# Opening-phase schedule of the two-layer graph kernel: order of pieces, steps and statistics, and per-block forming of the held sums on GpSimd

A Trainium2 kernel in raw Bass, reviewed for correctness before it was run.

## The reference

~~~python
import numpy as np
import jax
import jax.numpy as jnp
def _softmax(x, axis=-1):
    return jax.nn.softmax(x, axis=axis)
def _gelu(x):
    return jax.nn.gelu(x, approximate=True)
def _silu(x):
    return jax.nn.silu(x)
def _sigmoid(x):
    return jax.nn.sigmoid(x)
def _layernorm(x, axis=-1, eps=1e-05):
    m = jnp.mean(x, axis=axis, keepdims=True)
    v = jnp.var(x, axis=axis, keepdims=True)
    return (x - m) / jnp.sqrt(v + eps)
def _scatter_add(tgt, idx, src, axis=0):
    return tgt.at[idx].add(src)
def _segment_sum(src, seg, n):
    return jax.ops.segment_sum(src, seg, n)
kernel_name = 'mk_adj_preln_d2_adj_r2_9ce8bd'
def setup_inputs(seed: int=0):
    np.random.seed(seed)
    _w = jnp.asarray
    def _rec_inputs():
        import jax
        import jax.numpy as jnp
        _gk = jax.random.key(seed)
        x = 7.22e-05 + 1 * jax.random.normal(jax.random.fold_in(_gk, 1), (2048, 512), jnp.float32)
        _a = jax.random.bernoulli(jax.random.fold_in(_gk, 2), 0.00390625, (2048, 2048))
        _a = jnp.logical_or(_a, jnp.swapaxes(_a, -1, -2))
        _a = jnp.logical_or(_a, jnp.eye(2048, dtype=bool))
        _af = _a.astype(jnp.float32)
        _d = jnp.maximum(_af.sum(-1), 1.0) ** (-0.5)
        _af = _af * _d[..., :, None] * _d[..., None, :]
        adj = _af
        return (x, adj)
    x, adj = _rec_inputs()
    def _L0_gnn_setup():
        import jax, jax.numpy as jnp
        import numpy as np
        N = 4096
        D = 512
        def adjacent_mat(adj):
            adj = adj + jnp.eye(adj.shape[0], dtype=adj.dtype)
            deg = jnp.sum(adj, axis=1)
            dinv = jnp.where(deg > 0, deg ** (-0.5), 0.0).astype(adj.dtype)
            return dinv[:, None] * adj * dinv[None, :]
        key = jax.random.key(seed)
        k1, k2 = jax.random.split(key)
        x = jax.random.normal(k1, (N, D), dtype=jnp.float32)
        Coefficient2 = 1e-08 * jnp.ones((N, N), dtype=jnp.float32)
        A = jax.random.uniform(k2, (N, N), dtype=jnp.float32)
        return {'x': x, 'Coefficient2': Coefficient2, 'A': A}
    _L0_gnn_all = _L0_gnn_setup()
    _L0_gnn_in = {k: v for k, v in _L0_gnn_all.items() if k in ()}
    del _L0_gnn_all
    def _L1_gnn_setup():
        import jax, jax.numpy as jnp
        import numpy as np
        NBITS = 4
        N_NODES = 4096
        IN_F = 512
        OUT_F = 512
        def _act_quant(x, alpha, b):
            n = float(2 ** b - 1)
            xd = x / alpha
            xc = jnp.minimum(xd, 1.0)
            xq = jnp.round(xc * n) / n
            return xq * alpha
        def _weight_quant(w, alpha, b):
            n = float(2 ** b - 1)
            wd = w / alpha
            wc = jnp.clip(wd, -1.0, 1.0)
            wq = jnp.round(jnp.abs(wc) * n) / n * jnp.sign(wc)
            return wq * alpha
        key = jax.random.key(seed)
        k1, k2, k3 = jax.random.split(key, 3)
        stdv = 1.0 / np.sqrt(OUT_F)
        inp = {'input': jax.random.uniform(k1, (N_NODES, IN_F), dtype=jnp.float32), 'adj': jax.random.uniform(k2, (N_NODES, N_NODES), dtype=jnp.float32), 'adj_scaling_factor': jnp.float32(2.0), 'weight': jax.random.uniform(k3, (IN_F, OUT_F), minval=-stdv, maxval=stdv, dtype=jnp.float32), 'wgt_alpha': jnp.float32(3.0), 'act_alpha': jnp.float32(1.0), 'act_alpha2': jnp.float32(1.0)}
        return inp
    _L1_gnn_all = _L1_gnn_setup()
    _L1_gnn_in = {k: v for k, v in _L1_gnn_all.items() if k in ('adj_scaling_factor', 'weight', 'wgt_alpha', 'act_alpha', 'act_alpha2')}
    del _L1_gnn_all
    return {'x': x, 'adj': adj, 'L1_gnn_adj_scaling_factor': _L1_gnn_in['adj_scaling_factor'], 'L1_gnn_weight': _L1_gnn_in['weight'], 'L1_gnn_wgt_alpha': _L1_gnn_in['wgt_alpha'], 'L1_gnn_act_alpha': _L1_gnn_in['act_alpha'], 'L1_gnn_act_alpha2': _L1_gnn_in['act_alpha2']}
def reference(x, adj, L1_gnn_adj_scaling_factor, L1_gnn_weight, L1_gnn_wgt_alpha, L1_gnn_act_alpha, L1_gnn_act_alpha2):
    import jax
    import jax.numpy as jnp
    def _L0_gnn_ref(x, Coefficient2, A):
        import jax, jax.numpy as jnp
        import numpy as np
        N = 4096
        D = 512
        def adjacent_mat(adj):
            adj = adj + jnp.eye(adj.shape[0], dtype=adj.dtype)
            deg = jnp.sum(adj, axis=1)
            dinv = jnp.where(deg > 0, deg ** (-0.5), 0.0).astype(adj.dtype)
            return dinv[:, None] * adj * dinv[None, :]
        A_c = jax.lax.stop_gradient(A)
        adj = adjacent_mat((A_c + A_c.T) * 0.5)
        y = Coefficient2 @ adj
        y = y @ x
        return y
    def _L1_gnn_ref(input, adj, adj_scaling_factor, weight, wgt_alpha, act_alpha, act_alpha2):
        import jax, jax.numpy as jnp
        import numpy as np
        NBITS = 4
        N_NODES = 4096
        IN_F = 512
        OUT_F = 512
        def _act_quant(x, alpha, b):
            n = float(2 ** b - 1)
            xd = x / alpha
            xc = jnp.minimum(xd, 1.0)
            xq = jnp.round(xc * n) / n
            return xq * alpha
        def _weight_quant(w, alpha, b):
            n = float(2 ** b - 1)
            wd = w / alpha
            wc = jnp.clip(wd, -1.0, 1.0)
            wq = jnp.round(jnp.abs(wc) * n) / n * jnp.sign(wc)
            return wq * alpha
        bit = NBITS
        wb = bit - 1
        mean = jax.lax.stop_gradient(jnp.mean(weight))
        std = jax.lax.stop_gradient(jnp.std(weight, ddof=1))
        w_norm = (weight - mean) / std
        weight_q = _weight_quant(w_norm, wgt_alpha, wb)
        x = _act_quant(input, act_alpha, bit)
        wgt_delta = wgt_alpha / (2 ** (bit - 1) - 1)
        act_delta = act_alpha / (2 ** bit - 1)
        support = jnp.matmul(x / act_delta, weight_q / wgt_delta)
        support = support * act_delta * wgt_delta
        support = jax.nn.relu(support)
        support_q = _act_quant(support, act_alpha2, bit)
        support_delta = act_alpha2 / (2 ** bit - 1)
        output = jnp.matmul(adj / adj_scaling_factor, support_q / support_delta)
        return output * adj_scaling_factor * support_delta
    h = jnp.maximum(_layernorm(x, axis=-1), 0.0)
    x = x + _L0_gnn_ref(h, adj, adj)
    h = jnp.maximum(_layernorm(x, axis=-1), 0.0)
    x = x + _L1_gnn_ref(h, adj, L1_gnn_adj_scaling_factor, L1_gnn_weight, L1_gnn_wgt_alpha, L1_gnn_act_alpha, L1_gnn_act_alpha2)
    return x
_drawn_inputs = setup_inputs
def setup_inputs(seed=0):
    import zlib
    import numpy as np
    out = dict(_drawn_inputs(seed))
    spreads = {}
    factors = {}
    for name, (base, spread) in spreads.items():
        noise = np.random.default_rng([zlib.crc32(name.encode()), seed]).standard_normal(out[name].shape)
        drawn = base * np.exp(spread * noise) if base else spread * noise
        out[name] = jnp.asarray(drawn.astype(out[name].dtype))
    for name, factor in factors.items():
        out[name] = (out[name] * factor).astype(out[name].dtype)
    return out
~~~

## The kernel before

This version passed the check below.

~~~python
from contextlib import ExitStack
import concourse.bass as bass
from concourse import mybir
ALU = mybir.AluOpType
ACT = mybir.ActivationFunctionType
AX_X = mybir.AxisListType.X
F32 = mybir.dt.float32
F32R = mybir.dt.float32r
BF16 = mybir.dt.bfloat16
P = 128
GROUP = 4
RING = 2
A_STAGE = 3
STAGE = 4
LN_EPS = 1e-5
ACT_LEVELS = 15.0
WGT_LEVELS = 7.0
ROUND = 12582912.0
FREE = 1
TINY = 2.0 ** -100
def chain_plans(starts):
    plans = {"act": {}, "dve": {}, "pe": {}}
    for j, s in enumerate(starts):
        for eng, parts in (("dve", ((s, 0), (s + 2, 1), (s + 4, 2), (s + 7, 3))),
                           ("act", ((s + 1, 0), (s + 3, 1), (s + 5, 2), (s + 6, 3))),
                           ("pe", ((s + 3, 2), (s + 4, 3)))):
            for k, part in parts:
                plans[eng].setdefault(k, []).append((j, part))
    return plans
def wait_for(eng, sem, value):
    if isinstance(value, int) and value <= 0:
        return
    eng.wait_ge(sem, value)
def gnn_layers_kernel(
    nc: bass.Bass,
    x: bass.AP,
    adj: bass.AP,
    weight: bass.AP,
    params: bass.AP,
    out: bass.AP,
):
    N, D = x.shape
    NB = N // P
    NG = NB // GROUP
    DC = D // P
    GC = GROUP * P
    STEPS = NG * NB
    assert N % (P * GROUP) == 0 and D == 512 and NB == NG * GROUP and DC == GROUP
    u_dram = nc.dram_tensor("u_scratch", [N, D], F32).ap()
    x1_dram = nc.dram_tensor("x1_scratch", [N, D], F32).ap()
    adj_rows = adj.rearrange("(k p) n -> p k n", p=P)
    x_rows = x.rearrange("(k p) d -> p k d", p=P)
    u_rows = u_dram.rearrange("(k p) d -> p k d", p=P)
    x1_rows = x1_dram.rearrange("(k p) d -> p k d", p=P)
    out_rows = out.rearrange("(k p) d -> p k d", p=P)
    w_rows = weight.rearrange("(c p) n -> p c n", p=P)
    plans = chain_plans([1, 3, 5, 8])
    last_plans = chain_plans([1, 3, 5, 7])
    SHELLS = [1, 2, 3, 0]
    PIECES = []
    HELD = []
    for at, t in enumerate(SHELLS):
        PIECES.append((t, t))
        for c in SHELLS[at + 1:]:
            PIECES += [(c, t), (t, c)]
        HELD.append(len(PIECES) - 1)
    FIRST_K = [t * GROUP + r for t in SHELLS for r in range(GROUP)]
    X_BEFORE = {2: 0, 7: 1, 11: 2, 13: 3}
    PE_OPENING = ([("piece", n) for n in range(8)]
                  + [("step", 0), ("piece", 8), ("step", 1), ("piece", 9), ("piece", 10), ("step", 2),
                     ("piece", 11), ("step", 3), ("piece", 12), ("step", 4), ("piece", 13), ("step", 5),
                     ("piece", 14), ("step", 6), ("piece", 15)] + [("step", n) for n in range(7, NB)])
    STATS_AFTER = {3: 0, 9: 1, 12: 2, 14: 3}
    OPENING = []
    for what, n in PE_OPENING:
        if what == "piece":
            OPENING.append((what, n))
            if n in HELD:
                OPENING.append(("degree", HELD.index(n)))
            if n in STATS_AFTER:
                OPENING.append(("stats", STATS_AFTER[n]))
        else:
            if n == 0:
                OPENING.append((what, 0))
            if n + 1 < NB:
                OPENING.append((what, n + 1))
    assert len(PIECES) == NG * NG and NG == 4
    LINKS_CHAINS = 7 * GROUP
    with ExitStack() as ctx:
        def sb(name, shape, dt, where=ctx):
            return where.enter_context(nc.sbuf_tensor(name, shape, dt))
        def pb(name, shape, dt):
            return ctx.enter_context(nc.psum_tensor(name, shape, dt))
        def sem(name):
            return ctx.enter_context(nc.semaphore(name))
        adjT = sb("adjT", [P, NB, N], F32)
        with ExitStack() as left:
            vec = sb("vec", [P, NB, D], F32, left)
        sq_wide = sb("sq_wide", [P, NB, D], F32R)
        with ExitStack() as before_wq:
            ones = sb("ones", [P, P], F32, before_wq)
        wq = sb("wq", [P, DC, D], BF16)
        ident16 = sb("ident16", [P, P], BF16)
        par = sb("par", [P, 4], F32)
        ipar = sb("ipar", [P, 4], F32)
        delta = sb("delta", [P, 4], F32)
        levels = sb("levels", [P, 2], F32)
        kappa = sb("kappa", [P, 1], F32)
        dinv = sb("dinv", [P, NB], F32)
        stats = sb("stats", [P, GROUP, 6], F32)
        mv = sb("mv", [P, GROUP, 2], F32)
        var_ = sb("var_", [P, NB], F32)
        root = sb("root", [P, NB], F32)
        rs = sb("rs", [P, NB], F32)
        newton = sb("newton", [P, NB], F32)
        nbias = sb("nbias", [P, GROUP], F32)
        gscale = sb("gscale", [P, NB], F32)
        gbias = sb("gbias", [P, NB], F32)
        wst = sb("wst", [P, 2 * DC + 2], F32)
        rowpart = sb("rowpart", [P, NG, NB], F32)
        colpart = sb("colpart", [P, NG * NB], F32)
        rowsum = sb("rowsum", [P, NB], F32)
        colsum = sb("colsum", [P, NB], F32)
        deg = sb("deg", [P, NB], F32)
        halves = sb("halves", [P, 4 * RING, D], F32R)
        hi, lo, vhi, vlo = (halves[:, i * RING:(i + 1) * RING, :] for i in range(4))
        hi_wide, lo_wide = (halves[:, i * 2 * RING:(i + 1) * 2 * RING, :] for i in range(2))
        with ExitStack() as early:
            a_stage = sb("a_stage", [P, A_STAGE, GROUP, GC], F32, early)
            ident32 = sb("ident32", [P, P], F32, early)
        rows = sb("rows", [P, GROUP, D], F32)
        h2q = sb("h2q", [P, D], BF16)
        h2qT = sb("h2qT", [P, DC, P], BF16)
        with ExitStack() as first:
            b_stage = sb("b_stage", [P, STAGE, GC], F32, first)
            w_sb = sb("w_sb", [P, DC, D], F32, first)
        sq = sb("sq", [P, NB, D], BF16)
        acc = pb("acc", [P, GROUP, D], F32)
        bank = [pb(f"bank{i}", [P, GC], F32) for i in range(GROUP)]
        sup = bank[0]
        t16 = bank[1][:, :].bitcast(BF16)
        vhi32 = vhi.bitcast(F32)
        def step(phase, q, k):
            return phase * STEPS + q * NB + k
        def held(n):
            r = n % GROUP
            if n < 2 * GROUP:
                return adjT[:, r, 0:GC]
            return a_stage[:, HELD[n // GROUP] % A_STAGE, r, :]
        def slots(phase, q, k):
            n = step(phase, q, k)
            if phase < 2:
                return hi[:, k % RING, :], lo[:, k % RING, :], n - RING + 1
            free = n - 2 * RING + 1
            if isinstance(q, int):
                free = max(free, min(n - RING + 1, 2 * STEPS))
            return hi_wide[:, k % (2 * RING), :], lo_wide[:, k % (2 * RING), :], free
        params_loaded = sem("params_loaded")
        w_loaded = sem("w_loaded")
        x_loaded = [sem(f"x_loaded{i}") for i in range(NG)]
        a_loaded = [sem(f"a_loaded{i}") for i in range(A_STAGE)]
        ident_made = sem("ident_made")
        ident_zeroed = sem("ident_zeroed")
        ones_made = sem("ones_made")
        a_rowsummed = sem("a_rowsummed")
        bank_filled = [sem(f"bank_filled{i}") for i in range(GROUP)]
        bank_drained = [sem(f"bank_drained{i}") for i in range(GROUP)]
        w_stat = sem("w_stat")
        w_total = sem("w_total")
        w_mean = sem("w_mean")
        var_made = sem("var_made")
        root_made = sem("root_made")
        norm_made = sem("norm_made")
        g_made = sem("g_made")
        wq_made = sem("wq_made")
        link_sem = sem("link_sem")
        b_loaded = [sem(f"b_loaded{i}") for i in range(STAGE)]
        b_formed = sem("b_formed")
        hi_made = sem("hi_made")
        lo_made = sem("lo_made")
        vhi_made = sem("vhi_made")
        vlo_made = sem("vlo_made")
        steps_done = sem("steps_done")
        acc_ready = sem("acc_ready")
        acc_drained = sem("acc_drained")
        u_made = sem("u_made")
        u_stored = sem("u_stored")
        u_loaded = [sem(f"u_loaded{i}") for i in range(NG)]
        xr_loaded = [sem(f"xr_loaded{i}") for i in range(GROUP)]
        x1_stored = [sem(f"x1_stored{i}") for i in range(GROUP)]
        x1_loaded = [sem(f"x1_loaded{i}") for i in range(GROUP)]
        out_stored = [sem(f"out_stored{i}") for i in range(GROUP)]
        h2_made = sem("h2_made")
        h2q_made = sem("h2q_made")
        h2qT_ready = sem("h2qT_ready")
        h2qT_made = sem("h2qT_made")
        sup_ready = sem("sup_ready")
        sup_made = sem("sup_made")
        sq_widened_act = sem("sq_widened_act")
        sq_widened_dve = sem("sq_widened_dve")
        sq_made = sem("sq_made")
        root_weights = NG + 1
        root_block = root_weights + 1
        block = ctx.enter_context(nc.Block())
        @block.sync
        def _(sp):
            sp.sem_inc(u_stored, FREE * 16)
            for n, (rg, cg) in enumerate(PIECES):
                if n in X_BEFORE:
                    group_rows = slice(SHELLS[X_BEFORE[n]] * GROUP, (SHELLS[X_BEFORE[n]] + 1) * GROUP)
                    sp.dma_start(vec[:, group_rows, :], x_rows[:, group_rows, :]
                                 ).then_inc(x_loaded[X_BEFORE[n]], 16)
                before = n - A_STAGE
                wait_for(sp, bank_filled[GROUP - 1], before + 1)
                wait_for(sp, a_rowsummed, before + 1)
                if before in HELD:
                    sp.wait_ge(b_formed, GROUP * (HELD.index(before) + 1))
                sp.dma_start(a_stage[:, n % A_STAGE, :, :],
                             adj_rows[:, rg * GROUP:(rg + 1) * GROUP, cg * GC:(cg + 1) * GC]
                             ).then_inc(a_loaded[n % A_STAGE], 16)
            sp.wait_ge(bank_filled[GROUP - 1], len(PIECES) - 1)
            sp.wait_ge(a_rowsummed, len(PIECES) - 1)
            def load_b(q):
                for k in range(NB):
                    sp.wait_ge(hi_made, step(0, q, k) - STAGE + 1)
                    sp.wait_ge(lo_made, step(0, q, k) - STAGE + 1)
                    sp.dma_start(b_stage[:, k % STAGE, :],
                                 adj_rows[:, k, bass.ds(q * GC, GC)]).then_inc(b_loaded[k % STAGE], 16)
                    if k == 7:
                        store_u(q - 1)
            def store_u(q):
                sp.wait_ge(u_made, GROUP * (q + 1))
                sp.dma_start(u_rows[:, bass.ds(q * GROUP, GROUP), :], rows[:, :, :]).then_inc(u_stored, 16)
            with sp.Fori(1, NG) as q:
                load_b(q)
            sp.dma_start(w_sb[:, :, :], w_rows).then_inc(w_loaded, 16)
            for g in range(NG - 1):
                sp.wait_ge(vlo_made, step(0, NG - 1, GROUP * (g + 1)))
                sp.wait_ge(vhi_made, step(0, NG - 1, GROUP * (g + 1)))
                if g == 0:
                    sp.wait_ge(u_stored, 16 * (FREE + NG - 1))
                sp.dma_start(vec[:, g * GROUP:(g + 1) * GROUP, :],
                             u_rows[:, g * GROUP:(g + 1) * GROUP, :]).then_inc(u_loaded[g], 16)
            store_u(NG - 1)
            sp.wait_ge(u_stored, 16 * (FREE + NG))
            sp.wait_ge(vlo_made, STEPS)
            sp.wait_ge(vhi_made, STEPS)
            sp.dma_start(vec[:, NB - GROUP:NB, :], u_rows[:, NB - GROUP:NB, :]).then_inc(u_loaded[NG - 1], 16)
            for j in range(GROUP):
                sp.dma_start(rows[:, j, :], x_rows[:, j, :]).then_inc(xr_loaded[j], 16)
            def store_x1(q):
                for j in range(GROUP):
                    sp.wait_ge(acc_drained, GROUP * (NG + q) + j + 1)
                    sp.dma_start(x1_rows[:, bass.ds(q * GROUP + j, 1), :], rows[:, j:j + 1, :]
                                 ).then_inc(x1_stored[j], 16)
            with sp.Fori(1, NG) as q:
                store_x1(q - 1)
                for j in range(GROUP):
                    sp.wait_ge(sq_made, GROUP * (q - 1) + j + 1)
                    sp.dma_start(rows[:, j:j + 1, :], x_rows[:, bass.ds(q * GROUP + j, 1), :]
                                 ).then_inc(xr_loaded[j], 16)
            store_x1(NG - 1)
            for j in range(GROUP):
                sp.wait_ge(sq_made, GROUP * (NG - 1) + j + 1)
                sp.wait_ge(x1_stored[j], 16 * NG)
                sp.dma_start(rows[:, j, :], x1_rows[:, j, :]).then_inc(x1_loaded[j], 16)
            def store_out(q):
                for j in range(GROUP):
                    sp.wait_ge(acc_drained, GROUP * (2 * NG + q) + j + 1)
                    sp.dma_start(out_rows[:, bass.ds(q * GROUP + j, 1), :], rows[:, j:j + 1, :]
                                 ).then_inc(out_stored[j], 16)
            with sp.Fori(1, NG) as q:
                store_out(q - 1)
                for j in range(GROUP):
                    sp.wait_ge(out_stored[j], 16 * q)
                    sp.dma_start(rows[:, j:j + 1, :], x1_rows[:, bass.ds(q * GROUP + j, 1), :]
                                 ).then_inc(x1_loaded[j], 16)
            store_out(NG - 1)
            for j in range(GROUP):
                sp.wait_ge(out_stored[j], 16 * NG)
        @block.gpsimd
        def _(pool):
            nc.gpsimd.memset(ident32[:, :], 0.0).then_inc(ident_zeroed, 1)
            nc.gpsimd.memset(ident16[:, :], 0.0).then_inc(ident_zeroed, 1)
            nc.gpsimd.memset(ones[:, :], 1.0).then_inc(ones_made, 1)
            pool.wait_ge(ident_zeroed, 2)
            for m in (ident32, ident16):
                nc.gpsimd.affine_select(out=m[:, :], in_=m[:, :], compare_op=ALU.not_equal, fill=1.0,
                                        base=0, pattern=[[-1, P]], channel_multiplier=1
                                        ).then_inc(ident_made, 1)
            def split_step(n, s, k):
                pool.wait_ge(vhi_made, n + 1)
                wait_for(pool, steps_done, n - RING + 1)
                nc.gpsimd.tensor_tensor(vlo[:, s % RING, :], vec[:, k, :], vhi32[:, s % RING, :],
                                        ALU.subtract).then_inc(vlo_made, 1)
            def split_low(phase, q):
                for k in range(NB):
                    split_step(step(phase, q, k), k, k)
            def form_held(shell):
                piece, t = HELD[shell], SHELLS[shell]
                pool.wait_ge(a_loaded[piece % A_STAGE], 16 * (piece // A_STAGE + 1))
                if shell > 1:
                    pool.wait_ge(a_rowsummed, piece + 1)
                    pool.wait_ge(bank_filled[GROUP - 1], piece + 1)
                for kk in range(GROUP):
                    pool.wait_ge(bank_drained[kk], piece if shell < NG - 1 else piece + 1)
                if shell == 1:
                    pool.wait_ge(hi_made, GROUP)
                    pool.wait_ge(lo_made, GROUP)
                for r in range(GROUP):
                    nc.gpsimd.tensor_tensor(held(shell * GROUP + r), a_stage[:, piece % A_STAGE, r, :],
                                            adjT[:, t * GROUP + r, 0:GC], ALU.add).then_inc(b_formed, 1)
            for what, n in OPENING:
                if what == "degree":
                    form_held(n)
                elif what == "step":
                    split_step(n, n, FIRST_K[n])
            with pool.Fori(1, NG) as q:
                split_low(0, q)
            for phase in range(1, 2):
                split_low(phase, 0)
                with pool.Fori(1, NG) as q:
                    split_low(phase, q)
            pool.wait_ge(lo_made, 2 * STEPS)
            for k in range(NB):
                hi_slot, lo_slot, free = slots(2, 0, k)
                pool.wait_ge(hi_made, step(2, 0, k) + 1)
                pool.wait_ge(steps_done, free)
                nc.gpsimd.tensor_tensor(lo_slot, adjT[:, k, 0:GC], hi_slot.bitcast(F32), ALU.subtract
                                        ).then_inc(lo_made, 1)
        @block.scalar
        def _(act):
            act.sem_inc(h2qT_made, FREE)
            act.sem_inc(sup_made, FREE)
            act.dma_start(par[:, :], params[:, :]).then_inc(params_loaded, 16)
            def take_root(count, width):
                act.wait_ge(var_made, count)
                nc.scalar.activation(root[:, 0:width], var_[:, 0:width], ACT.Sqrt).then_inc(root_made, 1)
            def drain_piece(n):
                rg, cg = PIECES[n]
                if n == len(PIECES) - 1:
                    act.wait_ge(lo_made, 2 * GROUP)
                for kk in range(GROUP):
                    kb = cg * GROUP + kk
                    act.wait_ge(bank_filled[kk], n + 1)
                    nc.scalar.activation(adjT[:, kb, rg * GC:(rg + 1) * GC], bank[kk][:, :], ACT.Copy,
                                         accum_out=colpart[:, rg * NB + kb:rg * NB + kb + 1]
                                         ).then_inc(bank_drained[kk], 1)
            def split_first(n):
                wait_for(act, steps_done, n - RING + 1)
                if n % GROUP == 0:
                    act.wait_ge(norm_made, n // GROUP + 1)
                k = FIRST_K[n]
                nc.scalar.activation(vec[:, k, :], vec[:, k, :], ACT.Relu, bias=gbias[:, k:k + 1],
                                     scale=gscale[:, k:k + 1]).then_inc(g_made, 1)
                act.wait_ge(g_made, n + 1)
                nc.scalar.activation(vhi[:, n % RING, :], vec[:, FIRST_K[n], :], ACT.Copy
                                     ).then_inc(vhi_made, 1)
                act.wait_ge(b_formed, n + 1)
                nc.scalar.activation(hi[:, n % RING, :], held(n), ACT.Copy).then_inc(hi_made, 1)
            for what, n in OPENING:
                if what == "piece":
                    drain_piece(n)
                elif what == "degree":
                    take_root(n + 1, 2 * GROUP)
                elif what == "step":
                    split_first(n)
            def split_high(phase, q, k):
                n = step(phase, q, k)
                hi_slot, _, free = slots(phase, q, k)
                wait_for(act, steps_done, free)
                if phase < 2:
                    if phase == 1 and isinstance(q, int) and k % GROUP == 0:
                        act.wait_ge(u_loaded[k // GROUP], 16)
                    nc.scalar.activation(vhi[:, k % RING, :], vec[:, k, :], ACT.Copy).then_inc(vhi_made, 1)
                if phase == 0:
                    act.wait_ge(b_formed, n + 1)
                    piece = b_stage[:, k % STAGE, :]
                else:
                    piece = adjT[:, k, bass.ds(q * GC, GC)]
                nc.scalar.activation(hi_slot, piece, ACT.Copy).then_inc(hi_made, 1)
            def weight_sums(k):
                if k < DC:
                    if k == 0:
                        act.wait_ge(w_loaded, 16)
                    wait_for(act, w_stat, k)
                    nc.scalar.activation(bank[3][:, :], w_sb[:, k, :], ACT.Copy,
                                         accum_out=wst[:, k:k + 1]).then_inc(w_stat, 1)
                elif 6 <= k < 6 + DC:
                    if k == 6:
                        act.wait_ge(w_mean, 1)
                    act.wait_ge(w_stat, DC + k - 6)
                    nc.scalar.activation(bank[3][:, :], w_sb[:, k - 6, :], ACT.Square,
                                         bias=wst[:, 2 * DC:2 * DC + 1],
                                         accum_out=wst[:, DC + k - 6:DC + k - 5]).then_inc(w_stat, 1)
                elif k == 11:
                    take_root(root_weights, 1)
            def widen(k):
                if k == 0:
                    act.wait_ge(vlo_made, 2 * STEPS)
                act.wait_ge(sq_made, k + 1)
                nc.scalar.activation(sq_wide[:, k, :], sq[:, k, :], ACT.Copy).then_inc(sq_widened_act, 1)
            def chain(g, j, part):
                i = g * GROUP + j
                if part == 0:
                    take_root(root_block + i, 1)
                elif part == 1:
                    act.wait_ge(norm_made, NG + 1 + i)
                    act.wait_ge(x1_stored[j], 16 * (g + 1))
                    nc.scalar.activation(rows[:, j, :], rows[:, j, :], ACT.Relu, bias=nbias[:, 0:1],
                                         scale=rs[:, 0:1]).then_inc(h2_made, 1)
                elif part == 2:
                    act.wait_ge(h2qT_ready, i + FREE + 1)
                    act.wait_ge(sup_ready, i + FREE)
                    nc.scalar.activation(h2qT[:, :, :], t16[:, 0:D].rearrange("p (c r) -> p c r", c=DC),
                                         ACT.Copy).then_inc(h2qT_made, 1)
                else:
                    act.wait_ge(sup_ready, i + FREE + 1)
                    nc.scalar.activation(rows[:, j, :], sup[:, :], ACT.Relu, scale=delta[:, 2:3]
                                         ).then_inc(sup_made, 1)
            def group(phase, q, plan, g=None):
                for k in range(NB):
                    if phase == 2 and isinstance(q, int) and k < NB // 2:
                        widen(k)
                    split_high(phase, q, k)
                    if phase == 1 and isinstance(q, int):
                        weight_sums(k)
                    for j, part in plan.get(k, ()):
                        chain(g, j, part)
            with act.Fori(1, NG) as q:
                group(0, q, {})
            group(1, 0, {})
            with act.Fori(1, NG) as q:
                group(1, q, plans["act"], q - 1)
            group(2, 0, last_plans["act"], NG - 1)
            with act.Fori(1, NG) as q:
                group(2, q, {})
        @block.vector
        def _(dve):
            links = [0, 0]
            rounds = [0]
            def link(ins):
                links[1] += 1
                ins.then_inc(link_sem, 1)
                dve.wait_ge(link_sem, rounds[0] + links[0] + links[1])
            def links_close(times, per=None):
                assert per is None or links[1] == per, links
                links[0] += links[1] * times
                links[1] = 0
                rounds[0] = 0
            def rsqrt(width, requests):
                v, y, a = var_[:, 0:width], rs[:, 0:width], newton[:, 0:width]
                dve.wait_ge(root_made, requests)
                link(nc.vector.reciprocal(y, root[:, 0:width]))
                if width == 1:
                    link(nc.vector.scalar_tensor_tensor(out=a, in0=y, scalar=v, in1=y,
                                                        op0=ALU.mult, op1=ALU.mult))
                else:
                    link(nc.vector.tensor_tensor(a, y, v, ALU.mult))
                    link(nc.vector.tensor_tensor(a, a, y, ALU.mult))
                link(nc.vector.tensor_scalar(a, a, -0.5, 1.5, ALU.mult, ALU.add))
                link(nc.vector.tensor_tensor(y, y, a, ALU.mult))
            dve.wait_ge(params_loaded, 16)
            link(nc.vector.reciprocal(ipar[:, :], par[:, :]))
            link(nc.vector.tensor_scalar(delta[:, 0:1], par[:, 2:3], 1.0 / ACT_LEVELS, None, ALU.mult))
            link(nc.vector.tensor_scalar(delta[:, 1:2], par[:, 1:2], 1.0 / WGT_LEVELS, None, ALU.mult))
            link(nc.vector.tensor_tensor(delta[:, 2:3], delta[:, 0:1], delta[:, 1:2], ALU.mult))
            link(nc.vector.tensor_scalar(delta[:, 3:4], par[:, 3:4], 1.0 / ACT_LEVELS, None, ALU.mult))
            link(nc.vector.tensor_tensor(kappa[:, :], par[:, 0:1], ipar[:, 0:1], ALU.mult))
            link(nc.vector.tensor_tensor(kappa[:, :], kappa[:, :], delta[:, 3:4], ALU.mult))
            link(nc.vector.tensor_scalar(levels[:, :], ipar[:, 2:4], ACT_LEVELS, None, ALU.mult))
            links_close(1)
            def sum_piece(n):
                rg, cg = PIECES[n]
                dve.wait_ge(a_loaded[n % A_STAGE], 16 * (n // A_STAGE + 1))
                nc.vector.tensor_reduce(out=rowpart[:, cg, rg * GROUP:(rg + 1) * GROUP],
                                        in_=a_stage[:, n % A_STAGE, :, :], op=ALU.add, axis=AX_X
                                        ).then_inc(a_rowsummed, 1)
            def statistics(shell):
                dve.wait_ge(x_loaded[shell], 16)
                for j in range(GROUP):
                    ins = nc.vector.bn_stats(out=stats[:, j, :], in_=vec[:, SHELLS[shell] * GROUP + j, :])
                link(ins)
                for j in range(GROUP):
                    ins = nc.vector.bn_aggr(out=mv[:, j, :], in_=stats[:, j, :])
                link(ins)
                link(nc.vector.tensor_scalar(var_[:, 0:GROUP], mv[:, :, 1], LN_EPS, None, ALU.add))
            def degrees(shell):
                blocks = slice(SHELLS[shell] * GROUP, (SHELLS[shell] + 1) * GROUP)
                deg_t = deg[:, blocks]
                dve.wait_ge(a_rowsummed, HELD[shell] + 1)
                for b in range(GROUP):
                    dve.wait_ge(bank_drained[b], HELD[shell] + 1)
                link(nc.vector.tensor_reduce(out=rowsum[:, blocks], in_=rowpart[:, :, blocks]
                                             .rearrange("p c b -> p b c"), op=ALU.add, axis=AX_X))
                link(nc.vector.tensor_reduce(out=colsum[:, blocks],
                                             in_=colpart[:, :].rearrange("p (c b) -> p b c", c=NG)[:, blocks, :],
                                             op=ALU.add, axis=AX_X))
                link(nc.vector.tensor_tensor(deg_t, rowsum[:, blocks], colsum[:, blocks], ALU.add))
                link(nc.vector.tensor_scalar(deg_t, deg_t, 0.5, 1.0, ALU.mult, ALU.add))
                nc.vector.tensor_scalar(var_[:, GROUP:2 * GROUP], deg_t, TINY, None, ALU.max
                                        ).then_inc(var_made, 1)
                rsqrt(2 * GROUP, shell + 1)
                link(nc.vector.scalar_tensor_tensor(out=dinv[:, blocks], in0=deg_t, scalar=0.0,
                                                    in1=rs[:, GROUP:2 * GROUP], op0=ALU.is_gt, op1=ALU.mult))
                link(nc.vector.tensor_tensor(gscale[:, blocks], rs[:, 0:GROUP], dinv[:, blocks], ALU.mult))
                nc.vector.scalar_tensor_tensor(out=gbias[:, blocks], in0=mv[:, :, 0], scalar=-1.0,
                                               in1=gscale[:, blocks], op0=ALU.mult, op1=ALU.mult
                                               ).then_inc(norm_made, 1)
            def split_first(n):
                dve.wait_ge(hi_made, n + 1)
                wait_for(dve, steps_done, n - RING + 1)
                nc.vector.tensor_tensor(lo[:, n % RING, :], held(n), hi[:, n % RING, :].bitcast(F32),
                                        ALU.subtract).then_inc(lo_made, 1)
            for what, n in OPENING:
                if what == "piece":
                    for m in ([n] if n < 9 else [9, 10] if n == 9 else [n + 1] if n + 1 < len(PIECES) else []):
                        sum_piece(m)
                elif what == "degree":
                    degrees(n)
                elif what == "stats":
                    statistics(n)
                else:
                    split_first(n)
            links_close(1)
            def weights(k):
                mean, total, wf = wst[:, 2 * DC:2 * DC + 1], wst[:, 2 * DC + 1:2 * DC + 2], w_sb[:, :, :]
                if k == 5:
                    dve.wait_ge(w_total, 1)
                    link(nc.vector.tensor_reduce(out=total, in_=bank[0][:, 0:DC], op=ALU.add, axis=AX_X))
                    nc.vector.tensor_scalar(mean, total, -1.0 / (D * D), None, ALU.mult
                                            ).then_inc(w_mean, 1)
                elif k == 11:
                    dve.wait_ge(w_total, 2)
                    link(nc.vector.tensor_reduce(out=total, in_=bank[0][:, DC:2 * DC], op=ALU.add, axis=AX_X))
                    nc.vector.tensor_scalar(var_[:, 0:1], total, 1.0 / (D * D - 1), None, ALU.mult
                                            ).then_inc(var_made, 1)
                elif k == 12:
                    rsqrt(1, root_weights)
                    link(nc.vector.tensor_scalar(wf, wf, mean, rs[:, 0:1], ALU.add, ALU.mult))
                elif k == 13:
                    link(nc.vector.tensor_scalar(wf, wf, ipar[:, 1:2], 1.0, ALU.mult, ALU.min))
                elif k == 14:
                    link(nc.vector.tensor_scalar(wf, wf, -1.0, WGT_LEVELS, ALU.max, ALU.mult))
                elif k == 15:
                    nc.vector.tensor_scalar(wq[:, :, :], wf, ROUND, -ROUND, ALU.add, ALU.add
                                            ).then_inc(wq_made, 1)
            def form_b(q, k):
                dve.wait_ge(b_loaded[k % STAGE], 16 * ((q - 1) * (NB // STAGE) + k // STAGE + 1))
                nc.vector.tensor_tensor(b_stage[:, k % STAGE, :], b_stage[:, k % STAGE, :],
                                        adjT[:, k, bass.ds(q * GC, GC)], ALU.add).then_inc(b_formed, 1)
            def split_low(phase, q, k):
                hi_slot, lo_slot, free = slots(phase, q, k)
                piece = b_stage[:, k % STAGE, :] if phase == 0 else adjT[:, k, bass.ds(q * GC, GC)]
                dve.wait_ge(hi_made, step(phase, q, k) + 1)
                wait_for(dve, steps_done, free)
                nc.vector.tensor_tensor(lo_slot, piece, hi_slot.bitcast(F32), ALU.subtract
                                        ).then_inc(lo_made, 1)
            def wait_bank(phase, q, b):
                if b < GROUP - 1:
                    dve.wait_ge(acc_ready, (GROUP - 1) * (phase * NG + q) + b + 1)
                else:
                    dve.wait_ge(steps_done, step(phase, q, NB))
            def drain(phase, q):
                for b in range(GROUP):
                    wait_bank(phase, q, b)
                    if phase == 0:
                        if b == 0:
                            dve.wait_ge(u_stored, 16 * (q + FREE))
                        nc.vector.scalar_tensor_tensor(
                            out=rows[:, b:b + 1, :], in0=acc[:, b:b + 1, :], scalar=0.5,
                            in1=vec[:, bass.ds(q * GROUP + b, 1), :],
                            op0=ALU.mult, op1=ALU.add).then_inc(acc_drained, 1)
                    elif phase == 1:
                        dve.wait_ge(xr_loaded[b], 16 * (q + 1))
                        nc.vector.tensor_tensor(rows[:, b, :], rows[:, b, :], acc[:, b, :], ALU.add
                                                ).then_inc(acc_drained, 1)
                    else:
                        dve.wait_ge(x1_loaded[b], 16 * (q + 1))
                        nc.vector.scalar_tensor_tensor(
                            out=rows[:, b, :], in0=acc[:, b, :], scalar=kappa[:, 0:1], in1=rows[:, b, :],
                            op0=ALU.mult, op1=ALU.add).then_inc(acc_drained, 1)
            def scale_u(q):
                for b in range(GROUP):
                    dve.wait_ge(acc_drained, GROUP * q + b + 1)
                    nc.vector.tensor_scalar(rows[:, b, :], rows[:, b, :], dinv[:, bass.ds(q * GROUP + b, 1)],
                                            None, ALU.mult).then_inc(u_made, 1)
            def quantise(tile, inverse, result):
                link(nc.vector.tensor_scalar(tile, tile, inverse, ACT_LEVELS, ALU.mult, ALU.min))
                return nc.vector.tensor_scalar(result, tile, ROUND, -ROUND, ALU.add, ALU.add)
            def chain(g, j, part):
                i = g * GROUP + j
                if part == 0:
                    dve.wait_ge(acc_drained, NG * GROUP + i + 1)
                    nc.vector.bn_stats(out=stats[:, 0, :], in_=rows[:, j, :])
                    dve.drain()
                    link(nc.vector.bn_aggr(out=mv[:, 0, :], in_=stats[:, 0, :]))
                    nc.vector.tensor_scalar(var_[:, 0:1], mv[:, 0, 1:2], LN_EPS, None, ALU.add
                                            ).then_inc(var_made, 1)
                elif part == 1:
                    rsqrt(1, root_block + i)
                    nc.vector.scalar_tensor_tensor(out=nbias[:, 0:1], in0=mv[:, 0, 0:1], scalar=-1.0,
                                                   in1=rs[:, 0:1], op0=ALU.mult, op1=ALU.mult
                                                   ).then_inc(norm_made, 1)
                elif part == 2:
                    dve.wait_ge(h2_made, i + 1)
                    dve.wait_ge(h2qT_ready, i + FREE)
                    quantise(rows[:, j, :], levels[:, 0:1], h2q[:, :]).then_inc(h2q_made, 1)
                else:
                    dve.wait_ge(sup_made, i + FREE + 1)
                    quantise(rows[:, j:j + 1, :], levels[:, 1:2], sq[:, bass.ds(i, 1), :]
                             ).then_inc(sq_made, 1)
            def group(phase, q, drained, plan, g=None):
                rounds[0] = 0 if isinstance(q, int) or not plan else (q - 1) * LINKS_CHAINS
                for k in range(0, NB, 2):
                    if phase == 0:
                        form_b(q, k)
                        form_b(q, k + 1)
                    own_low = phase < 2 or not isinstance(q, int)
                    if phase == 2 and not own_low:
                        widen(k)
                    if own_low:
                        split_low(phase, q, k)
                    if k == 0 and drained:
                        drain(*drained)
                    for j, part in plan.get(k, ()):
                        chain(g, j, part)
                    if phase == 1 and isinstance(q, int):
                        weights(k)
                    if own_low:
                        split_low(phase, q, k + 1)
                    if phase == 1 and isinstance(q, int):
                        weights(k + 1)
                    if k == 0 and drained and drained[0] == 0:
                        scale_u(drained[1])
                    for j, part in plan.get(k + 1, ()):
                        chain(g, j, part)
            def widen(k):
                if k == 4:
                    dve.wait_ge(vlo_made, 2 * STEPS)
                    dve.wait_ge(vhi_made, 2 * STEPS)
                for b in {4: range(8, 12), 10: (12,), 12: (13,), 14: (14,)}.get(k, ()):
                    widen_block(b)
            def widen_block(b):
                dve.wait_ge(sq_made, b + 1)
                nc.vector.tensor_copy(sq_wide[:, b, :], sq[:, b, :]).then_inc(sq_widened_dve, 1)
            with dve.Fori(1, NG) as q:
                group(0, q, (0, q - 1), {})
            group(1, 0, (0, NG - 1), {})
            links_close(1)
            with dve.Fori(1, NG) as q:
                group(1, q, (1, q - 1), plans["dve"], q - 1)
            links_close(NG - 1, LINKS_CHAINS)
            group(2, 0, (1, NG - 1), last_plans["dve"], NG - 1)
            links_close(1, LINKS_CHAINS)
            widen_block(NB - 1)
            dve.wait_ge(lo_made, 2 * STEPS + NB)
            with dve.Fori(1, NG) as q:
                group(2, q, (2, q - 1), {})
            drain(2, NG - 1)
        @block.tensor
        def _(pe):
            pe.sem_inc(h2qT_ready, FREE)
            pe.sem_inc(sup_ready, FREE)
            pe.wait_ge(ones_made, 1)
            pe.wait_ge(ident_made, 2)
            def transpose_piece(n):
                pe.wait_ge(a_loaded[n % A_STAGE], 16 * (n // A_STAGE + 1))
                for kk in range(GROUP):
                    wait_for(pe, bank_drained[kk], n)
                    for r in range(GROUP):
                        ins = nc.tensor.transpose(bank[kk][:, r * P:(r + 1) * P],
                                                  a_stage[:, n % A_STAGE, r, kk * P:(kk + 1) * P],
                                                  ident32[:, :])
                    ins.then_inc(bank_filled[kk], 1)
            def mm_step(phase, q, k):
                n = step(phase, q, k)
                hi_slot, lo_slot, _ = slots(phase, q, k)
                pe.wait_ge(hi_made, n + 1)
                if phase < 2:
                    pe.wait_ge(vhi_made, n + 1)
                    pe.wait_ge(vlo_made, n + 1)
                    moving = vhi[:, k % RING, :]
                else:
                    if isinstance(q, int):
                        if k < NB // 2:
                            pe.wait_ge(sq_widened_act, k + 1)
                        else:
                            pe.wait_ge(sq_widened_dve, k - NB // 2 + 1)
                    moving = sq_wide[:, k, :]
                pe.wait_ge(lo_made, n + 1)
                first, last = k == 0, k == NB - 1
                for b in range(GROUP):
                    hi_b, lo_b = hi_slot[:, b * P:(b + 1) * P], lo_slot[:, b * P:(b + 1) * P]
                    if first:
                        wait_for(pe, acc_drained, GROUP * (phase * NG + q - 1) + b + 1)
                    nc.tensor.matmul(acc[:, b, :], hi_b, moving, start=first, stop=False)
                    if phase < 2:
                        nc.tensor.matmul(acc[:, b, :], hi_b, vlo[:, k % RING, :], start=False, stop=False)
                    ins = nc.tensor.matmul(acc[:, b, :], lo_b, moving, start=False, stop=last)
                    if b == GROUP - 1:
                        ins.then_inc(steps_done, 1)
                    elif last:
                        ins.then_inc(acc_ready, 1)
            def chain(i, part):
                if part == 2:
                    pe.wait_ge(h2q_made, i + 1)
                    pe.wait_ge(h2qT_made, i + FREE)
                    for c in range(DC):
                        ins = nc.tensor.transpose(t16[:, c * P:(c + 1) * P], h2q[:, c * P:(c + 1) * P],
                                                  ident16[:, :])
                    ins.then_inc(h2qT_ready, 1)
                elif part == 3:
                    pe.wait_ge(h2qT_made, i + FREE + 1)
                    pe.wait_ge(sup_made, i + FREE)
                    for c in range(DC):
                        ins = nc.tensor.matmul(sup[:, :], h2qT[:, c, :], wq[:, c, :],
                                               start=c == 0, stop=c == DC - 1)
                    ins.then_inc(sup_ready, 1)
            def group(phase, q, plan, g=None):
                for k in range(NB):
                    mm_step(phase, q, k)
                    if phase == 1 and isinstance(q, int) and k in (3, 9):
                        total_weights(1 + k // 6)
                    for j, part in plan.get(k, ()):
                        chain(g * GROUP + j, part)
            def total_weights(count):
                cols = slice((count - 1) * DC, count * DC)
                pe.wait_ge(w_stat, count * DC)
                nc.tensor.matmul(bank[0][:, cols], ones[:, :], wst[:, cols], start=True, stop=True
                                 ).then_inc(w_total, 1)
            for what, n in PE_OPENING:
                if what == "piece":
                    transpose_piece(n)
                elif what == "step":
                    mm_step(0, 0, n)
            with pe.Fori(1, NG) as q:
                group(0, q, {})
            group(1, 0, {})
            pe.wait_ge(wq_made, 1)
            with pe.Fori(1, NG) as q:
                group(1, q, plans["pe"], q - 1)
            group(2, 0, last_plans["pe"], NG - 1)
            with pe.Fori(1, NG) as q:
                group(2, q, {})
_OUTS = [((2048, 512), "float32")]
def kernel(**inputs):
    import numpy as _np
    import concourse.bacc as _bacc
    from concourse import mybir as _mybir
    from concourse.bass_utils import run_bass_kernel_spmd as _run
    def scalar(name):
        return _np.asarray(inputs[name]).reshape(1, 1)
    params = _np.ascontiguousarray(_np.broadcast_to(_np.concatenate(
        [scalar("L1_gnn_adj_scaling_factor"), scalar("L1_gnn_wgt_alpha"), scalar("L1_gnn_act_alpha"),
         scalar("L1_gnn_act_alpha2")], axis=1), (P, 4)))
    given = {"x": inputs["x"], "adj": inputs["adj"], "weight": inputs["L1_gnn_weight"], "params": params}
    nc = _bacc.Bacc("TRN2", target_bir_lowering=False, num_devices=1)
    arrays, args = {}, []
    for name, a in given.items():
        a = _np.ascontiguousarray(a)
        arrays[f"in_{name}_dram"] = a
        args.append(nc.dram_tensor(f"in_{name}_dram", a.shape, _mybir.dt.from_np(a.dtype), kind="ExternalInput").ap())
    for i, (shape, dtype) in enumerate(_OUTS):
        dt = _mybir.dt.from_np(_np.dtype(dtype))
        args.append(nc.dram_tensor(f"out_{i}_dram", shape, dt, kind="ExternalOutput").ap())
    gnn_layers_kernel(nc, *args)
    r = _run(nc, [arrays], core_ids=[0])
    return r.results[0]["out_0_dram"]
~~~

## The change

The change re-times the opening, in which adjacency pieces are transposed while the first group's matmul steps already run. Every piece from 8 on except 11 now has one step in front of it, and the layer-norm statistics and one x load move to slots that suit the new order. GpSimd forms the held sums one block at a time. The third and fourth shells are spread between the low-half subtractions, two blocks ahead of use, so that one burst of four adds no longer delays the steps.

~~~diff
--- before.py
+++ after.py
@@ -64,27 +64,24 @@
         for c in SHELLS[at + 1:]:
             PIECES += [(c, t), (t, c)]
         HELD.append(len(PIECES) - 1)
     FIRST_K = [t * GROUP + r for t in SHELLS for r in range(GROUP)]
-    X_BEFORE = {2: 0, 7: 1, 11: 2, 13: 3}
-    PE_OPENING = ([("piece", n) for n in range(8)]
-                  + [("step", 0), ("piece", 8), ("step", 1), ("piece", 9), ("piece", 10), ("step", 2),
-                     ("piece", 11), ("step", 3), ("piece", 12), ("step", 4), ("piece", 13), ("step", 5),
-                     ("piece", 14), ("step", 6), ("piece", 15)] + [("step", n) for n in range(7, NB)])
-    STATS_AFTER = {3: 0, 9: 1, 12: 2, 14: 3}
+    X_BEFORE = {2: 0, 8: 1, 11: 2, 13: 3}
+    PE_OPENING = [("piece", n) for n in range(8)]
+    for n in range(8, len(PIECES)):
+        if n != 11:
+            PE_OPENING.append(("step", n - 8 if n < 11 else n - 9))
+        PE_OPENING.append(("piece", n))
+    PE_OPENING += [("step", n) for n in range(7, NB)]
+    STATS_AFTER = {("piece", 3): 0, ("step", 1): 1, ("step", 5): 2, ("step", 7): 3}
     OPENING = []
     for what, n in PE_OPENING:
-        if what == "piece":
-            OPENING.append((what, n))
-            if n in HELD:
+        for share in [("piece", n)] if what == "piece" else [(what, m) for m in ([0, 1] if n == 0 else [n + 1]) if m < NB]:
+            OPENING.append(share)
+            if share[0] == "piece" and n in HELD:
                 OPENING.append(("degree", HELD.index(n)))
-            if n in STATS_AFTER:
-                OPENING.append(("stats", STATS_AFTER[n]))
-        else:
-            if n == 0:
-                OPENING.append((what, 0))
-            if n + 1 < NB:
-                OPENING.append((what, n + 1))
+            if share in STATS_AFTER:
+                OPENING.append(("stats", STATS_AFTER[share]))
     assert len(PIECES) == NG * NG and NG == 4
     LINKS_CHAINS = 7 * GROUP
     with ExitStack() as ctx:
         def sb(name, shape, dt, where=ctx):
@@ -295,27 +292,33 @@
                                         ALU.subtract).then_inc(vlo_made, 1)
             def split_low(phase, q):
                 for k in range(NB):
                     split_step(step(phase, q, k), k, k)
-            def form_held(shell):
-                piece, t = HELD[shell], SHELLS[shell]
-                pool.wait_ge(a_loaded[piece % A_STAGE], 16 * (piece // A_STAGE + 1))
-                if shell > 1:
-                    pool.wait_ge(a_rowsummed, piece + 1)
-                    pool.wait_ge(bank_filled[GROUP - 1], piece + 1)
-                for kk in range(GROUP):
-                    pool.wait_ge(bank_drained[kk], piece if shell < NG - 1 else piece + 1)
+            def form_held(n):
+                shell, r = n // GROUP, n % GROUP
+                piece = HELD[shell]
+                if r == 0:
+                    pool.wait_ge(a_loaded[piece % A_STAGE], 16 * (piece // A_STAGE + 1))
+                    if shell > 1:
+                        pool.wait_ge(a_rowsummed, piece + 1)
+                        pool.wait_ge(bank_filled[GROUP - 1], piece + 1)
+                    for kk in range(GROUP):
+                        pool.wait_ge(bank_drained[kk], piece if shell < NG - 1 else piece + 1)
                 if shell == 1:
-                    pool.wait_ge(hi_made, GROUP)
-                    pool.wait_ge(lo_made, GROUP)
-                for r in range(GROUP):
-                    nc.gpsimd.tensor_tensor(held(shell * GROUP + r), a_stage[:, piece % A_STAGE, r, :],
-                                            adjT[:, t * GROUP + r, 0:GC], ALU.add).then_inc(b_formed, 1)
+                    pool.wait_ge(hi_made, r + 1)
+                    pool.wait_ge(lo_made, r + 1)
+                nc.gpsimd.tensor_tensor(held(n), a_stage[:, piece % A_STAGE, r, :],
+                                        adjT[:, FIRST_K[n], 0:GC], ALU.add).then_inc(b_formed, 1)
             for what, n in OPENING:
-                if what == "degree":
-                    form_held(n)
+                if what == "degree" and n < 2:
+                    for r in range(GROUP):
+                        form_held(n * GROUP + r)
                 elif what == "step":
                     split_step(n, n, FIRST_K[n])
+                    if n == 2 * GROUP - 1:
+                        form_held(n + 1)
+                    if 2 * GROUP - 1 <= n < NB - 2:
+                        form_held(n + 2)
             with pool.Fori(1, NG) as q:
                 split_low(0, q)
             for phase in range(1, 2):
                 split_low(phase, 0)
~~~

## The check

The check is the build for the chip, then a run in the instruction-level simulator with its race detector on. The run must end, and the outputs must be finite and agree with the reference within bounds. The ways it can end:

A. it passes
B. a data race: two accesses to the same memory (SBUF, PSUM or DRAM) that nothing orders, a PSUM bank conflict among them
C. a semaphore race: a wait that different increments can meet, or an increment or clear that is not ordered with a wait and can change what the wait sees
D. deadlock or hang: instructions wait on each other for ever, whether the build finds the cycle, the simulator stops, or the run times out
E. NaN or inf turns up in an output or on the way
F. wrong values: finite, but they differ from the reference by more than the check allows
G. a read of memory that was never written or still holds another tile's data, or an access out of bounds
H. the build refuses the kernel: no space, an operand or instruction that the hardware rules do not allow, or a check of the builder such as low-precision accumulation
I. the chip stops the program with an error

## The review, before the run

**Unrolled orders.** `HELD` is [6, 11, 14, 15].
- PE: p0–p7, s0, p8, s1, p9, s2, p10, p11, s3, p12, s4, p13, s5, p14, s6, p15, s7–s15.
- ACT: p0–p6, root, p7, s0, s1, p8, s2, p9, s3, p10, p11, root, s4, p12, s5, p13, s6, p14, root, s7, p15, root, s8–s15.
- DVE: sums 0–6 with stats0, deg0, sum7, lo0, lo1, stats1, sum8, lo2, sum9, sum10, lo3, sum11, sum12, deg1, lo4, sum13, lo5, stats2, sum14, lo6, sum15, deg2, lo7, stats3, deg3, lo8–lo15.
- Pool: f0–3, vlo0–3, f4–7, vlo4–7, f8, f9, vlo8, f10, vlo9, f11, and so on to vlo13, f15, vlo14, vlo15.

**Counts.** `b_formed` gets 4+4 from the two "degree" entries, then f8 and f9 at n=7 and one each for n=8..13. That is 16 in ascending order. ACT's `act.wait_ge(b_formed, n + 1)` is always met: f(n+2) follows vlo n, and vlo n needs `vhi_made`, which ACT raises before its `b_formed` wait, and `steps_done` n-1, for which ACT has waited before that. DVE's later increments of `b_formed` come after `hi_made` 16, so after all of Pool's.

**Deadlock (least trusted).** The tight loops are these.
- PE s2 now precedes p10. It needs hi2, vlo2 and lo2. ACT does s2 right after p8, and DVE does lo2 after stats1 and sum8. Neither needs p10.
- stats1 needs `x_loaded[1]`, issued before the waits of load 8, so only `bank_filled` and `a_rowsummed` at 5 are required.
- sum14 stands before lo6. Load 14 needs p11, sum11 and `b_formed` 8. f7 needs `hi_made` and `lo_made` 4 and `bank_drained` 11, none of which depends on lo6.
- sum15 stands before lo7. Load 15 needs p12, which follows s3.
- deg3 needs ACT p15, which waits `lo_made` 8 (lo7 is earlier on DVE) and PE p15 (after s6, before s7).
- f8 waits for p14, sum14 and drains to 14. f12 waits for p15 and its drain, which ACT does before s8.

No cycle found.

**`held` scratch in adjT.** f4+r overwrites `adjT[:, r, 0:GC]`, which hi r and lo r read. The new `pool.wait_ge(hi_made, r + 1)` and `pool.wait_ge(lo_made, r + 1)` cover exactly that block. Piece 15 is the only drain into this region, and it waits `lo_made` 8.

**In-place forming in `a_stage`.** Slot 2 (piece 14) and slot 0 (piece 15) are guarded at r == 0 by `a_loaded`, `a_rowsummed`, `bank_filled[3]` and `bank_drained`. Later blocks run on the same engine, so those waits still hold. Operand `adjT[:, 12+r, 0:GC]` comes from piece 13, and `bank_drained` >= 14 covers it. `FIRST_K[n]` equals the former `t * GROUP + r`.

**Slot reuse by SP.** Load 9 waits `b_formed` 4 and load 14 waits 8, as before. Pieces 14 and 15 are never overwritten by a piece load.

**Overlays after the opening, now that forming is later.** `b_stage[0..2]` lie on slot 1, which holds no held block. SP has waited for 15 transposes and row sums. `b_stage[3]` lies on held(8), and its load waits `hi_made` and `lo_made` 16. `rows` lies on slot 0, and is written after `acc_ready` of step 15. `w_sb` is loaded three groups later.

**Statistics buffers.** stats k must fall between deg k-1 and deg k, since both use `var_` and `mv`. It does for all four. stats1 and stats2 follow lo0 and lo4, whose `hi_made` waits imply `norm_made`. stats3 follows deg2 with only lo7 between; in the passing version it followed deg2 directly, so the same-engine order there is not weaker. The `root` handshake is untouched, and the number of `link` calls is unchanged.

**Rings.** hi, lo, vhi and vlo still wait `steps_done` n-1 for two slots.

**PSUM.** Transposes use `bank`, steps use `acc`, and each bank keeps its filled/drained pair.

**Python and numerics.** The conditional iterable in the `for share` line parses, and `m < NB` drops step 16. The arithmetic and the accumulation order over `FIRST_K` are the same, with no new operand shapes.

Chances: A 0.92, B 0.025, C 0.01, D 0.025, E 0.003, F 0.007, G 0.004, H 0.004, I 0.002.

Forecast: A

## The result

The version passed the check.

## An earlier try

An earlier version of this change deadlocked:

~~~text
DeadlockException: Deadlock detected!
simulate(): machine quiescent with 50 timeline(s) still parked — deadlock:
  core 0 I-1000: parked on DeviceAcquire { device: Engine { engine: Activation, component: WAIT_STAGE }, role: OTHER, parts: DeviceParts { mask: 65535, mode: 0 } }
  core 0 I-1002: parked on DeviceAcquire { device: Engine { engine: Activation, component: WAIT_STAGE }, role: OTHER, parts: DeviceParts { mask: 65535, mode: 0 } }
  core 0 I-1004: parked on DeviceAcquire { device: Engine { engine: Activation, component: WAIT_STAGE }, role: OTHER, parts: DeviceParts { mask: 65535, mode: 0 } }
  core 0 I-1006: parked on DeviceAcquire { device: Engine { engine: Activation, component: WAIT_STAGE }, role: OTHER, parts: DeviceParts { mask: 65535, mode: 0 } }
  core 0 I-1008: parked on DeviceAcquire { device: Engine { engine: Activation, component: WAIT_STAGE }, role: OTHER, parts: DeviceParts { mask: 65535, mode: 0 } }
  core 0 I-1010: parked on DeviceAcquire { device: Engine { engine: Activation, component: ISSUE_QUEUE }, role: OTHER, parts: DeviceParts { mask: 65535, mode: 0 } }
[cut]
~~~

From that version to this one:

~~~diff
--- before.py
+++ after.py
@@ -68,8 +68,8 @@
     X_BEFORE = {2: 0, 8: 1, 11: 2, 13: 3}
     PE_OPENING = [("piece", n) for n in range(8)]
     for n in range(8, len(PIECES)):
-        if n != 12:
-            PE_OPENING.append(("step", n - 8 if n < 12 else n - 9))
+        if n != 11:
+            PE_OPENING.append(("step", n - 8 if n < 11 else n - 9))
         PE_OPENING.append(("piece", n))
     PE_OPENING += [("step", n) for n in range(7, NB)]
     STATS_AFTER = {("piece", 3): 0, ("step", 1): 1, ("step", 5): 2, ("step", 7): 3}
@@ -293,25 +293,31 @@
             def split_low(phase, q):
                 for k in range(NB):
                     split_step(step(phase, q, k), k, k)
-            def form_held(shell):
-                piece, t = HELD[shell], SHELLS[shell]
-                pool.wait_ge(a_loaded[piece % A_STAGE], 16 * (piece // A_STAGE + 1))
-                if shell > 1:
-                    pool.wait_ge(a_rowsummed, piece + 1)
-                    pool.wait_ge(bank_filled[GROUP - 1], piece + 1)
-                for kk in range(GROUP):
-                    pool.wait_ge(bank_drained[kk], piece if shell < NG - 1 else piece + 1)
+            def form_held(n):
+                shell, r = n // GROUP, n % GROUP
+                piece = HELD[shell]
+                if r == 0:
+                    pool.wait_ge(a_loaded[piece % A_STAGE], 16 * (piece // A_STAGE + 1))
+                    if shell > 1:
+                        pool.wait_ge(a_rowsummed, piece + 1)
+                        pool.wait_ge(bank_filled[GROUP - 1], piece + 1)
+                    for kk in range(GROUP):
+                        pool.wait_ge(bank_drained[kk], piece if shell < NG - 1 else piece + 1)
                 if shell == 1:
-                    pool.wait_ge(hi_made, GROUP)
-                    pool.wait_ge(lo_made, GROUP)
-                for r in range(GROUP):
-                    nc.gpsimd.tensor_tensor(held(shell * GROUP + r), a_stage[:, piece % A_STAGE, r, :],
-                                            adjT[:, t * GROUP + r, 0:GC], ALU.add).then_inc(b_formed, 1)
+                    pool.wait_ge(hi_made, r + 1)
+                    pool.wait_ge(lo_made, r + 1)
+                nc.gpsimd.tensor_tensor(held(n), a_stage[:, piece % A_STAGE, r, :],
+                                        adjT[:, FIRST_K[n], 0:GC], ALU.add).then_inc(b_formed, 1)
             for what, n in OPENING:
-                if what == "degree":
-                    form_held(n)
+                if what == "degree" and n < 2:
+                    for r in range(GROUP):
+                        form_held(n * GROUP + r)
                 elif what == "step":
                     split_step(n, n, FIRST_K[n])
+                    if n == 2 * GROUP - 1:
+                        form_held(n + 1)
+                    if 2 * GROUP - 1 <= n < NB - 2:
+                        form_held(n + 2)
             with pool.Fori(1, NG) as q:
                 split_low(0, q)
             for phase in range(1, 2):
~~~

## Which parts matter

Each of these was run through the same check:

- the change without its part at lines 68 to 86 (from `X_BEFORE = {2: 0, 7: 1, 11: 2, 13: 3}`) of the kernel before: passed the check
- the change without its part at lines 299 to 318 (from `def form_held(shell):`) of the kernel before: passed the check

## Why

The change passed because each wait a queue meets in the new opening order is met by work that stands earlier in the same queue or in a queue that can run ahead. The risk was deadlock, and the earlier try shows the margin.

**The order around piece 11.** ACT's `split_first` holds every fourth step with `act.wait_ge(norm_made, n // GROUP + 1)`. The second `norm_made` comes only from `degrees(1)` on DVE. That call waits for `bank_drained[b]` at `HELD[1] + 1`, which is 12, so ACT must have drained piece 11.

The helper engines run one step ahead of PE: PE's step 3 puts step 4 into `OPENING`. Here PE runs s2, p10, p11, s3. ACT, DVE and Pool therefore meet piece 11 and degree 1 before step 4.

**The earlier try.** It skipped the step at 12, so PE ran p10, s3, p11.
- On ACT, `split_first(4)` stood before `drain_piece(11)`. It waited for `norm_made` 2.
- On DVE, `split_first(4)` stood before `degrees(1)`. It waited for `hi_made` 5 from that same stalled ACT call.
- `degrees(1)`, the only source of `norm_made` 2, also needed the drain that ACT had not reached.

The printed lines show the Activation engine's wait stage and issue queue backed up. They name no semaphore, so the cycle is read from the code.

**What the runs isolate.** The version without the `form_held` part keeps the new order and passed. It differs from the earlier try only in 12 against 11 in `PE_OPENING`, so that placement decided the deadlock. The version without the order part also passed, so forming per block needs no new order, nor the reverse.

**Later norm waits.** Step 8 needs `norm_made` 3. `degrees(2)` needs the drain of piece 14, which ACT does before s7 and s8. Step 12 needs `norm_made` 4, and ACT drains piece 15 before s8.

**Scratch in `adjT`.** The fifth to eighth held blocks overwrite the first four in `adjT[:, r, 0:GC]`. `pool.wait_ge(hi_made, r + 1)` and `pool.wait_ge(lo_made, r + 1)` cover exactly the block about to be overwritten. A bound of `r` would leave at least the eighth block's write unordered against DVE's read of the fourth (not run). Piece 15 later lands there and waits for `lo_made` 8.

**In-place forming in `a_stage`.** Pieces 14 and 15 are formed over themselves. At `r == 0` Pool waits for `a_rowsummed`, `bank_filled` and `bank_drained`, and the other three blocks follow on the same queue. In this order other waits imply the `bank_filled` wait too: for piece 14, Pool's step 7 has waited for `vhi_made` 8, which ACT raises after it has waited for that piece's four filled banks, and for piece 15 the drain wait implies it.

**Overlays.** Held blocks now form later, but `b_stage[3]`, which lies on the ninth block, still waits for `hi_made` and `lo_made` 16. `rows`, over piece 15's slot, is written after `acc_ready` of step 15.

**Counts.** `b_formed` rises 4, 4, then f8 and f9 after step 7 and one after each of steps 8 to 13: 16 in all, in step order.

**Statistics.** Each `stats` stays before its own degree and, from the second on, after the degree before that, which keeps `mv` and `var_` whole.

The evidence does not settle whether the new order is faster, since no timing is shown.

## On a chip

No run above was on a chip, so timing there is open. The Trainium skill's "SBUF — State Buffer" says a VectorE instruction with two SBUF inputs and a GpSimd instruction that reads SBUF exclude each other, so DVE's subtractions and Pool's adds may delay one another. By the code's waits that changes when things happen, not the values.

## The review in hindsight

The forecast was right. What decided it was unrolling `OPENING` per engine: the ACT list "p10, p11, root, s4" and the DVE list "deg1, lo4" already contain the fact that keeps the version alive.

There is one real gap. The deadlock section walks the `b_formed`, `x_loaded`, load 14, load 15 and piece 15 loops, but never lists `act.wait_ge(norm_made, n // GROUP + 1)` for steps 4, 8 and 12. `norm_made` appears only under the statistics buffers, as something that `hi_made` implies. That wait is the one on which the earlier try hung, with a single piece standing one step later than here. "No cycle found" held, but its most delicate link was left unargued. The code shows it: step 4 needs degree 1, degree 1 needs ACT's drain of piece 11, and the helper engines take step 4 when PE takes step 3.

Naming deadlock as the least trusted place was sound, and the per-block `hi_made`/`lo_made` check closed the main race risk.

## What to carry to other kernels

When one list drives several in-order queues and some run a step ahead of others, unroll it for each engine. Then, for every semaphore wait, check that the work which raises it does not depend on something later in the waiter's own queue. Include waits that fire only on some trips, such as every fourth step: here one piece placed behind one step instead of before it was the difference between a deadlock and a passing order.
